# A change to a kernel

A Trainium2 kernel in raw Bass. Each change is traced through the code before it is run; then its result is given, and at the end why.

## The inputs

From the reference program:

~~~python
kernel_name = 'mk_flamingo_gated_d2_seqx_r8_1e4a97'
~~~

The reference program's inputs, by name, type and shape:

~~~text
x: float32 [16, 256, 128]
ctx_1024: float32 [16, 64, 128]
mask_BxS2_if1: int32 [16, 64]
mask_BxS2_ik0: int32 [16, 64]
g_xattn: float32 [2]
g_ffn: float32 [2]
L0_xattn_Wq: float32 [128, 128]
L0_xattn_Wk: float32 [128, 128]
L0_xattn_Wv: float32 [128, 128]
L0_xattn_Wo: float32 [128, 128]
L0_ffn_wqkv: float32 [2, 128, 1536]
L0_ffn_q_scale: float32 [2, 64]
L0_ffn_k_scale: float32 [2, 64]
L0_ffn_wo: float32 [2, 512, 128]
L0_ffn_ln_g: float32 [2, 128]
L0_ffn_ln_b: float32 [2, 128]
L0_ffn_w1: float32 [2, 128, 682]
L0_ffn_b1: float32 [2, 682]
L0_ffn_w2: float32 [2, 341, 128]
L0_ffn_b2: float32 [2, 128]
L1_xattn_Wq: float32 [128, 128]
L1_xattn_bq: float32 [128]
L1_xattn_Wk: float32 [128, 128]
L1_xattn_bk: float32 [128]
L1_xattn_Wv: float32 [128, 128]
L1_xattn_bv: float32 [128]
L1_xattn_Wfc: float32 [128, 128]
L1_xattn_bfc: float32 [128]
L1_ffn_router_w: float32 [8, 128]
L1_ffn_w1: float32 [128, 1536]
L1_ffn_w2: float32 [1536, 128]
~~~

## The kernel

This version passes the check below. Parts that the changes do not touch are left out, as marked.

~~~python
from contextlib import ExitStack
import numpy as np
import concourse.bass as bass
from concourse import mybir
F32 = mybir.dt.float32
F32R = mybir.dt.float32r
BF16 = mybir.dt.bfloat16
I32 = mybir.dt.int32
U32 = mybir.dt.uint32
ALU = mybir.AluOpType
ACT = mybir.ActivationFunctionType
AX_X = mybir.AxisListType.X
P = 128
D = 128
B, S, SC = 16, 256, 64
T = B * S // P
UPS = S // P
XH, XD = 16, 8
XP = XH // 2
HALF = D // 2
LH, LD, WIN = 8, 64, 64
LP = LH // 2
INNER = LH * LD
QK_SCALE = 8
HID = 341
HCH = [128, 128, 85]
EW = [128] * 4 + [256] * 4
E = len(EW)
# ... lines 29 to 34 stand in the diff
    half = np.arange(0, LD, 2, dtype=f)
    inv = f(1.0) / np.power(f(10000.0), half / f(LD))
    t = np.arange(S, dtype=f)
    fr = t[:, None] * inv[None, :]
    fr = np.concatenate([fr, fr], -1)
    base = (half + f(0.4 * LD)) / f(1.4 * LD)
    power = (t - f(S // 2)) / f(WIN // 2)
    sc = np.power(base[None, :], power[:, None])
    sc = np.concatenate([sc, sc], -1).astype(f)
    cos, sin = np.cos(fr).astype(f), np.sin(fr).astype(f)
    sgn = np.concatenate([-np.ones(LD // 2, f), np.ones(LD // 2, f)])
    c = np.stack([cos * sc * f(QK_SCALE), cos / sc], 1)
    s = np.stack([sin * sc * sgn * f(QK_SCALE), sin / sc * sgn], 1)
    lay = lambda a: a.reshape(UPS, P, 2, LD).transpose(1, 0, 2, 3).reshape(P, -1).astype(f)
    return lay(c), lay(s)
def constants():
    f = np.float32
    p = np.arange(P)
    cos, sin = position_tables()
    own = (p[:, None] % HALF // XD == np.arange(XH // 2)[None, :]).astype(f)
    tri = np.zeros((P, P), f)
    tri[HALF, :] = 1
    tri[HALF + 1:, 0:WIN - 1] = np.eye(WIN - 1)
    k = np.arange(SC)
    causal = np.zeros((P, SC), f)
    causal[HALF + 1:] = np.where(k[None, :] > k[:SC - 1, None], AWAY, 0)
    half = (p[:, None] // SC == np.arange(2)[None, :]).astype(f)
    iota = np.broadcast_to(np.arange(E, dtype=f), (P, E))
    c32 = np.concatenate([np.eye(P, dtype=f), own, half, iota, cos, sin, tri, causal], 1)
    x, q = p // WIN, p % WIN
    m = np.zeros((P, UPS, 2, WIN), f)
    k = np.arange(WIN)
    for u in range(UPS):
        for w in (2 * u, 2 * u + 1):
# ... lines 69 to 75 stand in the diff
    return (w, w - 1 if w else None) if w % 2 == 0 else (w - 1, w)
def after(eng, sem, count):
    if count > 0:
        eng.wait_ge(sem, count)
def settle(eng, totals):
    for sem, count in totals:
        eng.wait_ge(sem, count)
class Shared:
    def __init__(self, nc, a, out, ctx):
        self.nc, self.a, self.out, self.ctx = nc, a, out, ctx
        def sb(name, cols, dt=F32, rows=P):
            return ctx.enter_context(nc.sbuf_tensor(name, [rows, cols], dt))
        self.x, self.y, self.y2 = sb("x", T * D), sb("y", T * D), sb("y2", T * D)
        self.c32 = sb("c32", a["c32"].shape[1])
        self.c16 = sb("c16", a["c16"].shape[1], BF16)
        c32, c16 = self.c32, self.c16
        self.ident = c32[:, 0:P]
        o, nt = P, UPS * 2 * LD
        self.own = c32[:, o:o + XH // 2]
# ... lines 95 to 118 left out
        self.wqkv, self.lwo = sb("wqkv", 3 * INNER), sb("lwo", LP * D)
        self.scl = sb("scl", 4 * LD)
# ... lines 121 to 126 left out
    def sem(self, name):
        return self.ctx.enter_context(self.nc.semaphore(name))
# ... lines 129 to 140 left out
class Phase:
# ... lines 142 to 147 left out
    def many(self, label, n, cols, dt=F32):
        return [self.sb(f"{label}{i}", cols, dt) for i in range(n)]
# ... lines 150 to 153 left out
def load_attention_weights(sp, g, l):
# ... lines 155 to 158 left out
    for i, name in enumerate(("L0_ffn_q_scale", "L0_ffn_k_scale")):
        v = a[name][l]
        sp.dma_start(g.scl[:, LD * i:LD * i + LD], v.partition_broadcast(P)).then_inc(g.s_aw, 16)
        lo = 2 * LD + LD * i
        sp.dma_start(g.scl[:, lo:lo + LD // 2], v[LD // 2:LD].partition_broadcast(P)).then_inc(g.s_aw, 16)
        sp.dma_start(g.scl[:, lo + LD // 2:lo + LD], v[0:LD // 2].partition_broadcast(P)).then_inc(g.s_aw, 16)
def load_mlp_weights(sp, g, l):
    a, bias = g.a, g.a["L0_ffn_b1"][l]
# ... lines 167 to 169 left out
    for c, k in enumerate(HCH):
        sp.dma_start(g.mw2[0:k, D * c:D * c + D], a["L0_ffn_w2"][l][P * c:P * c + k, :]).then_inc(g.s_mw, 16)
        sp.dma_start(g.vec[0:k, 2 + c:3 + c], col(bias[P * c:P * c + k])).then_inc(g.s_mw, 16)
        sp.dma_start(g.vec[0:k, 5 + c:6 + c], col(bias[HID + P * c:HID + P * c + k])).then_inc(g.s_mw, 16)
# ... lines 174 to 180 left out
class Norm:
    def __init__(self, g, name):
        self.g = g
        self.s_st, self.s_rs, self.s_nm = (g.sem(f"{name}_{i}") for i in ("stats", "rstd", "norm"))
# ... lines 185 to 195 left out
    def norm(self, v, k, t, dst, src):
        v.wait_ge(self.s_rs, 2 * k + 2)
        v.tensor_scalar(dst, src, t[:, 6:7], t[:, 9:10], ALU.subtract, ALU.mult).then_inc(self.s_nm, 1)
    def totals(self, k):
        return [(self.s_st, 2 * k), (self.s_rs, 2 * k), (self.s_nm, k)]
class Setup(Phase):
    def __init__(self, g):
        super().__init__(g, "c")
        self.s_w, self.s_mask, self.s_load, self.s_clear, self.s_tanh, self.s_c16, self.s_k, self.s_ks, self.s_kl, self.s_md, \
            self.s_vp, self.s_ve = (g.sem(f"c_{i}") for i in ("w", "mask", "load", "clear", "tanh", "c16", "k", "ks", "kl", "md",
# ... lines 206 to 210 left out
        self.maski, self.maskf = self.many("maski", 2, B * SC, I32), self.many("maskf", 2, B * SC)
# ... lines 212 to 232 left out
    def scalar(self, act):
# ... lines 234 to 252 left out
        for l in range(2):
            for i in range(2):
                act.wait_ge(self.s_k, 2 * l + i + 1)
                act.activation(g.kT[l][:, B * SC * i:B * SC * i + B * SC], self.ps_k[i][:, :], ACT.Identity,
                               bias=g.bk[:, i:i + 1] if l else 0.0).then_inc(self.s_ks, 1)
# ... lines 258 to 285 left out
    def vector(self, v):
# ... lines 287 to 292 left out
        for n in range(B):
            v.wait_ge(self.s_vp, n + 1)
            v.tensor_tensor(tok(g.vall[0], n), self.ps_v[n % 4][:, 0:D], g.maskc[:, n:n + 1].broadcast_to([P, D]), ALU.mult)\
# ... lines 296 to 299 left out
        for l in range(2):
            v.tensor_copy(self.maskf[l][:, :], self.maski[l][:, :]).then_inc(self.s_md, 1)
            v.wait_ge(self.s_md, 3 + 2 * l)
            v.tensor_scalar(g.padrow[l][HALF:HALF + 1, :], self.maskf[l][HALF:HALF + 1, :], 0.0, -1e10 * XD ** 0.5 if l else PADDED,
                            ALU.is_equal, ALU.mult).then_inc(self.s_md, 1)
# ... lines 305 to 309 left out
        v.tensor_tensor(kT, kT, self.maskf[1][:, :].unsqueeze(1).broadcast_to([P, 2, B * SC]), ALU.mult).then_inc(self.s_md, 1)
# ... lines 311 to 316 left out
class Cross(Phase):
    def __init__(self, g, first=None):
        super().__init__(g, "x")
        self.signals = first.signals if first else [g.sem(f"x_{i}") for i in (
            "z", "h", "hc", "q", "qc", "kb", "pr", "cr", "qr", "vb", "s", "e", "t", "tc", "o", "oc", "w", "up", "sm",
            "ot", "on", "nt", "nc")]
        self.s_z, self.s_h, self.s_hc, self.s_q, self.s_qc, self.s_kb, self.s_pr, self.s_cr, self.s_qr, self.s_vb, self.s_s, \
            self.s_e, self.s_t, self.s_tc, self.s_o, self.s_oc, self.s_w, self.s_up, self.s_sm, self.s_ot, self.s_on, \
            self.s_nt, self.s_nc = self.signals
        self.ln, self.ly = (first.ln, first.ly) if first else (Norm(g, "x_ln"), Norm(g, "x_ly"))
    def begin(self, l):
        self.room(l)
        self.st, self.st2, self.stat = self.many("st", 2, 16), self.many("st2", 2, 16), self.many("stat", 2, 2 * XH)
        self.h, self.hT = self.many("h", 2, D), self.many("hT", 2, D)
        self.qhh, self.qlm = self.many("qhh", 2, 2 * P, F32R), self.many("qlm", 2, 2 * P, F32R)
        self.e, self.eT = self.many("e", 2, XH * SC), self.many("eT", 2, XH * SC)
        self.od = self.many("od", 2, 2 * P)
        self.on, self.onT = self.many("on", 2, D), self.many("onT", 2, D)
        self.khl, self.khm = self.many("khl", 2, XH * SC, F32R), self.many("khm", 2, XH * SC, F32R)
        self.vpair = self.many("vpair", 2, XP * 32)
        self.ps_s, self.ps_t = self.bank("ps_s", 2), self.bank("ps_t", 2)
        self.ps_x, self.ps_q, self.ps_o, self.ps_w = (self.bank(f"ps{i}") for i in range(4))
        self.close()
    def totals(self, l):
# ... lines 341 to 343 left out
        done += [(s, k) for s in (self.s_h, self.s_hc, self.s_q, self.s_qc, self.s_qr, self.s_s, self.s_e, self.s_t,
                                  self.s_tc, self.s_o, self.s_oc, self.s_w, self.s_up, self.s_ot, self.s_nt, self.s_nc)]
# ... lines 346 to 352 left out
    def tensor(self, pe, l):
        g, ps_s, ps_t, ps_o, ps_w = self.g, self.ps_s, self.ps_t, self.ps_o, self.ps_w
        for s in range(T + 9):
# ... lines 356 to 364 left out
            if 0 <= n < T:
# ... lines 366 to 368 left out
                pe.transpose(self.ps_x[:, 0:P], self.h[n % 2][:, :], g.ident).then_inc(self.s_h, 1)
            n = s - 3
            if 0 <= n < T:
                k = T * l + n
                pe.wait_ge(self.s_hc, k + 1)
                after(pe, self.s_qc, k)
# ... lines 375 to 379 left out
            if 0 <= n < T:
                k = T * l + n
                pe.wait_ge(self.s_oc, k + 1)
# ... lines 383 to 386 left out
            if 0 <= n < T:
                k, b = T * l + n, n // 2
                pe.wait_ge(self.s_qc, k + 1)
# ... lines 390 to 395 left out
                for i in range(2):
                    dst, at, half = ps_s[:, 512 * i:512 * i + 512], slice(512 * i, 512 * i + 512), slice(P * i, P * i + P)
                    pe.matmul(dst, self.qhh[n % 2][:, half], self.khl[b % 2][:, at], start=True, stop=False)
                    m = pe.matmul(dst, self.qlm[n % 2][0:rows, half], self.khm[b % 2][0:rows, at], start=False, stop=True)
# ... lines 400 to 407 left out
            if 0 <= n < T:
                k = T * l + n
                pe.wait_ge(self.s_e, k + 1)
# ... lines 411 to 415 left out
            if 0 <= n < T:
# ... lines 417 to 420 left out
                for pair in range(XP):
                    r, j = divmod(pair, 4)
                    m = pe.matmul(ps_o[32 * j:32 * j + 32, P * r:P * r + P], self.vpair[b % 2][:, 32 * pair:32 * pair + 32],
                                  self.eT[n % 2][:, P * pair:P * pair + P], start=True, stop=True)
                m.then_inc(self.s_o, 1)
    def scalar(self, act, l):
        g, ps_o, ps_w = self.g, self.ps_o, self.ps_w
        for s in range(T + 9):
            n = s - 5
            if 0 <= n < T:
                act.wait_ge(self.s_sm, 2 * (T * l + n) + 2)
                act.activation(self.e[n % 2][:, :], self.e[n % 2][:, :], ACT.Exp, scale=XD ** -0.5).then_inc(self.s_e, 1)
            n = s - 2
            if 0 <= n < T:
                k = T * l + n
                act.wait_ge(self.s_h, k + 1)
                after(act, self.s_q, k - 1)
                act.activation(self.hT[n % 2][:, :], self.ps_x[:, 0:P], ACT.Copy).then_inc(self.s_hc, 1)
            n = s - 3
            if 0 <= n < T:
# ... lines 441 to 443 left out
                for i in range(2 if l else 1):
                    at = slice(P * i, P * i + P) if l else slice(0, 2 * P)
                    q = act.activation(self.qhh[n % 2][:, at], self.ps_q[:, at], ACT.Identity, bias=g.bq[:, i:i + 1] if l else 0.0)
                q.then_inc(self.s_qc, 1)
            n = s - 2
            if 0 <= n < T and n % 2 == 0:
# ... lines 450 to 452 left out
                act.activation(self.khm[b % 2][HALF:HALF + 1, :].rearrange("p (h k) -> p h k", k=SC),
                               g.padrow[l][HALF:HALF + 1, SC * b:SC * b + SC].unsqueeze(1).broadcast_to([1, XH, SC]), ACT.Copy)\
                    .then_inc(self.s_pr, 1)
            n = s - 8
            if 0 <= n < T:
# ... lines 458 to 460 left out
                act.activation(self.onT[n % 2][:, :], ps_w[:, P:2 * P], ACT.Copy).then_inc(self.s_nc, 1)
            n = s - 5
            if 0 <= n < T:
                k = T * l + n
                act.wait_ge(self.s_t, k + 1)
                after(act, self.s_o, k - 1)
                act.activation(self.eT[n % 2][:, :], self.ps_t[:, :], ACT.Copy).then_inc(self.s_tc, 1)
            n = s - 6
            if 0 <= n < T:
                k = T * l + n
                act.wait_ge(self.s_o, k + 1)
                after(act, self.s_ot, k - 1)
                act.activation(self.od[n % 2][:, :], ps_o[:, 0:2 * P], ACT.Copy).then_inc(self.s_oc, 1)
    def vector(self, v, l):
        g, ps_s, ps_o, ps_w = self.g, self.ps_s, self.ps_o, self.ps_w
        for t in self.qlm:
            v.tensor_copy(t[HALF:P, :].rearrange("p (i t) -> p i t", i=2), g.tri[HALF:P, :].unsqueeze(1).broadcast_to([HALF, 2, P]))\
                .then_inc(self.s_cr, 1)
        for t in self.khm:
            v.tensor_copy(t[HALF:P, :].rearrange("p (h k) -> p h k", k=SC), g.causal[HALF:P, :].unsqueeze(1).broadcast_to([HALF, XH, SC]))\
                .then_inc(self.s_cr, 1)
        for s in range(T + (9 if l else 11)):
            n = s - 9
            if 0 <= n < T:
                v.wait_ge(self.s_w, T * l + n + 1)
                v.scalar_tensor_tensor(out=tok(g.x, n), in0=ps_w[:, 0:D], scalar=g.tg[:, l:l + 1], in1=tok(g.x, n),
                                       op0=ALU.mult, op1=ALU.add).then_inc(self.s_up, 1)
            n = s - 7
            if 0 <= n < T:
# ... lines 490 to 493 left out
                inv = self.stat[n % 2][:, XH:2 * XH].rearrange("p (r e) -> p r e", e=2)
                v.reciprocal(inv, o4[:, :, 16:18]).then_inc(self.s_on, 1)
                v.wait_ge(self.s_on, 2 * k + 1)
                v.tensor_tensor(self.on[n % 2][:, :].rearrange("p (r e d) -> p r e d", e=2, d=XD),
                                o4[:, :, 0:16].rearrange("p r (e d) -> p r e d", e=2),
                                inv.unsqueeze(3).broadcast_to([P, XP, 2, XD]), ALU.mult).then_inc(self.s_on, 1)
            n = s
            if 0 <= n < T:
                self.ln.stats(v, T * l + n, self.st[n % 2], tok(g.x, n))
            n = s - 1
            if 0 <= n < T:
                after(v, self.s_h, T * l + n - 1)
                self.ln.norm(v, T * l + n, self.st[n % 2], self.h[n % 2][:, :], tok(g.x, n))
            n = s - 3
            if 0 <= n < T:
                k = T * l + n
                v.wait_ge(self.s_qc, k + 1)
                after(v, self.s_s, k - 1)
                up = slice(0, HALF)
                if l:
                    for i in range(2):
                        at = slice(P * i, P * i + P)
# ... lines 516 to 528 left out
            if 0 <= n < T:
                k = T * l + n
                v.wait_ge(self.s_s, k + 1)
                sc = ps_s[:, :].rearrange("p (h k) -> p h k", k=SC)
                v.tensor_reduce(self.stat[n % 2][:, 0:XH], sc, AX_X, ALU.max, negate=True).then_inc(self.s_sm, 1)
                v.wait_ge(self.s_sm, 2 * k + 1)
                after(v, self.s_t, k - 1)
                v.tensor_tensor(self.e[n % 2][:, :].rearrange("p (h k) -> p h k", k=SC), sc,
                                self.stat[n % 2][:, 0:XH].unsqueeze(2).broadcast_to([P, XH, SC]), ALU.add).then_inc(self.s_sm, 1)
    def gpsimd(self, p, l):
# ... lines 539 to 543 left out
        if l:
            for t in self.vpair:
                p.tensor_copy(t[:, :].rearrange("p (r c) -> p r c", c=32)[:, :, 16:18],
                              g.halves.unsqueeze(1).broadcast_to([P, XP, 2])).then_inc(self.s_z, 1)
            p.wait_ge(self.s_z, 6)
        for s in range(T + (4 if l else 10)):
# ... lines 550 to 553 left out
            if 0 <= n < T:
                self.ln.rstd(p, T * l + n, self.st[n % 2])
            n = s - 2
            if 0 <= n < T and n % 2 == 0:
                k, b = T * l + n, n // 2
                after(p, self.s_s, k - 2)
                for blk, rows in ((self.khl, P), (self.khm, HALF)):
                    src = g.kT[l][0:rows, :].rearrange("p (i n) -> p i n", i=2)[:, :, SC * b:SC * b + SC]
                    for i in range(2):
                        m = p.tensor_tensor(blk[b % 2][0:rows, 512 * i:512 * i + 512].rearrange("p (h k) -> p h k", k=SC),
                                            src[:, i, :].unsqueeze(1).broadcast_to([rows, XH // 2, SC]),
                                            g.own[0:rows, :].unsqueeze(2).broadcast_to([rows, XH // 2, SC]), ALU.mult)
# ... lines 566 to 568 left out
            if 0 <= n < T and n % 2 == 0:
                k, b = T * l + n, n // 2
                base = 3 * (T // 2) + 2 * b if l else 3 * b
                after(p, self.s_o, k - 2)
# ... lines 573 to 580 left out
                if not l:
                    p.tensor_tensor(self.vpair[b % 2][:, :].rearrange("p (r c) -> p r c", c=32)[:, :, 16:18],
                                    g.halves.unsqueeze(1).broadcast_to([P, XP, 2]),
                                    g.maskc[:, b:b + 1].unsqueeze(2).broadcast_to([P, XP, 2]), ALU.mult).then_inc(self.s_vb, 1)
def load_shifted(sp, h, s_d, src, n, k):
    r = n % UNROLL
    sp.dma_start(h[r][:, 0:64], src[:, D * n:D * n + 64]).then_inc(s_d[r], 16)
    sp.dma_start(h[r][1:P, 64:D], src[0:P - 1, D * n + 64:D * n + D]).then_inc(s_d[r], 16)
    if n % 2:
        sp.dma_start(h[r][0:1, 64:D], src[P - 1:P, D * n - 64:D * n]).then_inc(s_d[r], 16)
def landed(k):
    return (48 if k % 2 else 32) * (k // UNROLL + 1)
class Local(Phase):
    def __init__(self, g, first=None):
        super().__init__(g, "a")
        self.signals = first.signals if first else [g.sem(f"a_{i}") for i in (
            "tab", "z", "h", "hc", "vc", "t", "kc", "s", "en", "et", "o", "oc", "y", "yc", "qk", "v", "sq", "r", "ss", "n",
            "hr", "wh", "wr", "nq", "qc", "mx", "e", "ec")]
        self.s_tab, self.s_z, self.s_h, self.s_hc, self.s_vc, self.s_t, self.s_kc, self.s_s, self.s_en, self.s_et, self.s_o, \
# ... lines 600 to 606 stand in the diff
        self.rtab = self.sb("rtab", 2 * nt)
        self.h = self.many("h", UNROLL, D)
        self.hT, self.hTr = self.many("hT", UNROLL, D, F32R), self.many("hTr", UNROLL, D, F32R)
# ... lines 610 to 616 stand in the diff
        self.e, self.eT = self.many("e", 2, LP * 2 * P), self.many("eT", 2, LP * 2 * P)
        self.oT = self.many("oT", 2, INNER)
        self.ps_qk, self.ps_s, self.ps_t = self.bank("ps_qk", 2), self.bank("ps_s", 2), self.bank("ps_t", 2)
        self.ps_a, self.ps_b = self.bank("ps_a"), self.bank("ps_b")
        self.close()
# ... lines 622 to 639 stand in the diff
        pe.matmul(dst, h[:, :], self.wqr[:, lo:lo + 512], start=False, stop=False)
        return pe.matmul(dst, hr[:, :], self.wqh[:, lo:lo + 512], start=False, stop=True)
    def scores(self, pe, pair, e, x, u, b):
        rows, at = slice(LD * e, LD * e + LD), P * (LP * e + pair)
        ky = self.kTr[b % 2][rows, S * pair:S * pair + S].rearrange("p (w k) -> p w k", k=WIN)
        own, other = local_keys(2 * u + x)
        if other is None:
            ky = ky[:, own:own + 1, :].broadcast_to([LD, 2, WIN])
        elif other < own:
            ky = ky[:, other:own + 1, :][:, ::-1, :]
        else:
            ky = ky[:, own:other + 1, :]
        dst = self.ps_s[WIN * x:WIN * x + WIN, at:at + P].rearrange("p (w k) -> p w k", k=WIN)
        return pe.matmul(dst, self.qT[u][rows, P * pair + WIN * x:P * pair + WIN * x + WIN], ky, start=False, stop=(pair == LP - 1))
    def tensor(self, pe, l):
        g, ps_s, ps_t, ps_a, ps_b = self.g, self.ps_s, self.ps_t, self.ps_a, self.ps_b
        pe.wait_ge(self.s_wh, l + 1)
        pe.wait_ge(self.s_wr, l + 1)
        for s in range(T + 8):
            n = s - 5
            if 0 <= n < T:
                k, u, b = T * l + n, n % 2, n // 2
                pe.wait_ge(self.s_qc, k + 1)
                pe.wait_ge(self.s_kc, k + 1)
                after(pe, self.s_e, 8 * k)
                for e in range(2):
                    pe.matmul(ps_s[:, 512 * e:512 * e + 512], g.ident16, g.lmask[:, u, :].unsqueeze(1).broadcast_to([P, LP, P]),
                              start=True, stop=False)
                for pair in range(LP):
                    for e in range(2):
                        for x in range(2):
                            m = self.scores(pe, pair, e, x, u, b)
                m.then_inc(self.s_s, 1)
            n = s - 1
            if 0 <= n < T:
                k = T * l + n
                pe.wait_ge(self.s_d[n % UNROLL], landed(k))
                after(pe, self.s_hc, k)
                after(pe, self.s_hr, k)
                after(pe, self.s_yc, k - 7)
                pe.transpose(ps_a[:, 0:P], self.h[n % UNROLL][:, :], g.ident).then_inc(self.s_h, 1)
            n = s - 6
            if 0 <= n < T:
                k = T * l + n
                pe.wait_ge(self.s_en, k + 1)
                pe.wait_ge(self.s_qc, min(k + 2, T * l + T))
                pe.wait_ge(self.s_kc, min(k + 2, T * l + T))
                for i in range(2 * LP):
                    m = pe.transpose(ps_t[:, P * i:P * i + P], self.e[n % 2][:, P * i:P * i + P], g.ident)
                m.then_inc(self.s_et, 1)
            n = s - 7
            if 0 <= n < T:
# ... lines 692 to 699 stand in the diff
                    for x in range(2):
                        vv = self.vx[b % 2] if 2 * u + x == 2 else self.vt[n % UNROLL]
                        for e in range(2):
                            at = P * (LP * e + pair) + WIN * x
                            m = pe.matmul(ps_b[LD * e:LD * e + LD, P * pair + WIN * x:P * pair + WIN * x + WIN],
                                          vv[:, P * pair + LD * e:P * pair + LD * e + LD],
                                          self.eT[u][:, at:at + WIN], start=True, stop=True)
                m.then_inc(self.s_o, 1)
# ... lines 708 to 716 stand in the diff
            if 0 <= n < T:
                k = T * l + n
                pe.wait_ge(self.s_hc, k + 1)
                pe.wait_ge(self.s_hr, k + 1)
                after(pe, self.s_r, 4 * k)
                after(pe, self.s_sq, 2 * k)
                for i in range(2):
                    self.project_h(pe, self.ps_qk[:, 512 * i:512 * i + 512], n, 512 * i).then_inc(self.s_qk, 1)
            n = s - 8
            if 0 <= n < T:
                k = T * l + n
                pe.wait_ge(self.s_oc, k + 1)
                after(pe, self.s_yc, k)
                pe.wait_ge(self.s_hc, min(k + 8, T * l + T))
                pe.wait_ge(self.s_hr, min(k + 8, T * l + T))
                for pair in range(LP):
                    m = pe.matmul(ps_a[:, 0:D], self.oT[n % 2][:, P * pair:P * pair + P], g.lwo[:, D * pair:D * pair + D],
                                  start=(pair == 0), stop=(pair == LP - 1))
                m.then_inc(self.s_y, 1)
            n = s - 4
            if 0 <= n < T:
                k = T * l + n
                after(pe, self.s_vc, k)
                after(pe, self.s_oc, k - 2)
                self.project_h(pe, ps_b[:, :], n, 1024).then_inc(self.s_v, 1)
    def scalar(self, act, l):
# ... lines 743 to 749 stand in the diff
                act.wait_ge(self.s_h, k + 1)
                after(act, self.s_v, k - UNROLL + 1)
                act.activation(self.hT[n % UNROLL][:, :], self.ps_a[:, 0:P], ACT.Copy).then_inc(self.s_hc, 1)
            n = s - 6
            if 0 <= n < T:
                k = T * l + n
                act.wait_ge(self.s_et, k + 1)
                after(act, self.s_o, k - 1)
# ... lines 758 to 769 stand in the diff
                after(act, self.s_ss, k)
                act.wait_ge(self.s_qk, 2 * k + 1)
                act.activation(self.sq[:, 0:INNER], self.ps_qk[:, 0:INNER], ACT.Square).then_inc(self.s_sq, 1)
            n = s - 4
            if 0 <= n < T:
                k, u, b = T * l + n, n % 2, n // 2
                act.wait_ge(self.s_t, k + 1)
                after(act, self.s_s, k - 1)
                act.activation(self.kTr[b % 2][:, :].rearrange("p (r t) -> p r t", t=S)[:, :, P * u:P * u + P],
                               ps_t[:, 512:1024].rearrange("p (r t) -> p r t", t=P), ACT.Copy).then_inc(self.s_kc, 1)
            n = s - 2
            if 0 <= n < T:
                k = T * l + n
                act.wait_ge(self.s_qk, 2 * k + 2)
                act.activation(self.sq[:, INNER:], self.ps_qk[:, INNER:], ACT.Square).then_inc(self.s_sq, 1)
            n = s - 4
            if 0 <= n < T:
# ... lines 787 to 803 stand in the diff
        v.wait_ge(g.s_aw, g.n_aw * (l + 1))
        for u in range(UPS):
            for i, src in enumerate((g.cos_t, g.sin_t)):
                w = 2 * LD
                v.tensor_tensor(self.rtab[:, nt * i + w * u:nt * i + w * u + w], src[:, w * u:w * u + w],
                                g.scl[:, w * i:w * i + w], ALU.mult).then_inc(self.s_tab, 1)
        v.wait_ge(self.s_tab, 4 * (l + 1))
        v.wait_ge(self.s_z, 2 * (l + 1))
        v.wait_ge(self.s_wh, l + 1)
        v.tensor_tensor(self.wqr[:, :], g.wqkv[:, :], self.wqh[:, :], ALU.subtract).then_inc(self.s_wr, 1)
        for s in range(T + 8):
# ... lines 815 to 843 stand in the diff
                v.wait_ge(self.s_r, 4 * k + 4)
                v.tensor_tensor(r, r, self.rot2[:, 0:INNER], ALU.add).then_inc(self.s_nq, 1)
            n = s - 4
            if 0 <= n < T:
                k = T * l + n
                v.wait_ge(self.s_t, k + 1)
                after(v, self.s_s, k - 1)
# ... lines 851 to 857 stand in the diff
            if 0 <= n < T:
                k, u = T * l + n, n % 2
                after(v, self.s_n, 4 * (k - 1) + 1)
                after(v, self.s_nq, k)
                after(v, self.s_t, k - 1)
                for i in range(2):
                    v.wait_ge(self.s_sq, 2 * k + i + 1)
                    at = slice(INNER * i, INNER * i + INNER)
                    qk, out1, out2 = (t[:, at].rearrange("p (h d) -> p h d", d=LD) for t in (ps_qk, self.rot[u], self.rot2))
                    lo = 2 * LD * u + LD * i
                    cos_, sin_ = self.rtab[:, lo:lo + LD], self.rtab[:, nt + lo:nt + lo + LD]
                    v.tensor_tensor(out1, qk, cos_.unsqueeze(1).broadcast_to([P, LH, LD]), ALU.mult).then_inc(self.s_r, 1)
                    swapped = qk.rearrange("p h (o d) -> p h o d", o=2)[:, :, ::-1, :]
                    v.tensor_tensor(out2.rearrange("p h (o d) -> p h o d", o=2), swapped,
                                    sin_.rearrange("p (o d) -> p o d", o=2).unsqueeze(1).broadcast_to([P, LH, 2, LD // 2]),
                                    ALU.mult).then_inc(self.s_r, 1)
            n = s - 8
            if 0 <= n < T:
                v.wait_ge(self.s_y, T * l + n + 1)
                v.tensor_tensor(tok(g.y2, n), self.ps_a[:, 0:D], tok(g.y, n), ALU.add).then_inc(self.s_yc, 1)
    def gpsimd(self, p, l):
        g = self.g
        for t in self.h[::UPS]:
            p.memset(t[0:1, 64:D], 0.0).then_inc(self.s_z, 1)
# ... lines 882 to 905 stand in the diff
        super().__init__(g, "f")
        self.signals = first.signals if first else [g.sem(f"f_{i}") for i in (
            "z", "t", "hc", "g", "a", "y", "yc", "gl", "ac", "up")]
        self.s_z, self.s_t, self.s_hc, self.s_g, self.s_a, self.s_y, self.s_yc, self.s_gl, self.s_ac, self.s_up = self.signals
        self.s_d = first.s_d if first else [g.sem(f"f_d{i}") for i in range(UNROLL)]
        self.ln = first.ln if first else Norm(g, "f_ln")
    def begin(self, l):
        self.room(l)
        self.h, self.hn, self.hT = self.many("h", UNROLL, D), self.many("hn", 2, D), self.many("hT", 2, D)
        self.st = self.many("st", 2, 16)
        self.gl, self.act, self.yo = self.many("gl", 2, 3 * P), self.many("act", 2, 3 * P), self.many("yo", 2, D)
        self.ps_x, self.ps_y = [self.bank(f"ps_x{i}") for i in range(2)], [self.bank(f"ps_y{i}") for i in range(2)]
        self.ps_a, self.ps_g = [self.bank(f"ps_a{i}") for i in range(2)], [self.bank(f"ps_g{i}") for i in range(2)]
        self.close()
    def totals(self, l):
        k = T * (l + 1)
        done = [(self.s_z, 4 * (l + 1)), (self.s_gl, 3 * k), (self.s_ac, 3 * k)] + ([(self.s_up, T)] if l else [])
        done += [(s, landed(k - UNROLL + r)) for r, s in enumerate(self.s_d)]
        done += [(s, k) for s in (self.s_t, self.s_hc, self.s_g, self.s_a, self.s_y, self.s_yc)]
        return done + self.ln.totals(k)
    def sync(self, sp, l):
        sp.wait_ge(self.s_z, 4 * l + 2)
        for n in range(T):
            k = T * l + n
            after(sp, self.ln.s_nm, k - UNROLL + 1)
            load_shifted(sp, self.h, self.s_d, self.g.y2, n, k)
    def tensor(self, pe, l):
        g = self.g
        pe.wait_ge(g.s_mw, g.n_mw * (l + 1))
        for s in range(T + 7):
# ... lines 936 to 942 left out
            if 0 <= n < T:
# ... lines 944 to 950 left out
                m.then_inc(self.s_y, 1)
# ... lines 952 to 965 left out
    def scalar(self, act, l):
        g = self.g
        act.wait_ge(g.s_mw, g.n_mw * (l + 1))
        for s in range(T + 5):
            n = s - 4
            if 0 <= n < T:
# ... lines 972 to 975 left out
                act.activation(self.hT[u][:, :], self.ps_x[u][:, 0:P], ACT.Identity, bias=g.vec[:, 1:2], scale=g.vec[:, 0:1])\
                    .then_inc(self.s_hc, 1)
            n = s - 5
            if 0 <= n < T:
# ... lines 980 to 982 left out
                for c, w in enumerate(HCH):
                    act.activation(self.gl[u][0:w, P * c:P * c + P], self.ps_g[u][0:w, P * c:P * c + P], ACT.Gelu,
                                   bias=g.vec[0:w, 5 + c:6 + c]).then_inc(self.s_gl, 1)
    def vector(self, v, l):
# ... lines 987 to 989 left out
        for s in range(T + 9):
            n = s - 6
            if 0 <= n < T:
# ... lines 993 to 995 left out
                after(v, self.s_y, k - 1)
                for c, w in enumerate(HCH):
                    at = slice(P * c, P * c + P)
                    v.scalar_tensor_tensor(out=self.act[u][0:w, at], in0=self.ps_a[u][0:w, at], scalar=g.vec[0:w, 2 + c:3 + c],
                                           in1=self.gl[u][0:w, at], op0=ALU.add, op1=ALU.mult).then_inc(self.s_ac, 1)
            n = s - 3
            if 0 <= n < T:
                after(v, self.s_t, T * l + n - 1)
                self.ln.norm(v, T * l + n, self.st[n % 2], self.hn[n % 2][:, :], self.h[n % UNROLL][:, :])
            n = s - 9
            if l and 0 <= n < T:
                v.wait_ge(self.s_yc, T + n + 1)
                v.scalar_tensor_tensor(out=tok(g.x, n), in0=self.yo[n % 2][:, :], scalar=g.tg[:, 2:3], in1=tok(g.x, n),
                                       op0=ALU.mult, op1=ALU.add).then_inc(self.s_up, 1)
            n = s - 8
            if 0 <= n < T:
                v.wait_ge(self.s_y, T * l + n + 1)
# ... lines 1013 to 1017 left out
            if 0 <= n < T:
                k = T * l + n
                v.wait_ge(self.s_d[n % UNROLL], landed(k))
                self.ln.stats(v, k, self.st[n % 2], self.h[n % UNROLL][:, :])
    def gpsimd(self, p, l):
# ... lines 1023 to 1026 left out
        for n in range(T):
            self.ln.rstd(p, T * l + n, self.st[n % 2])
class Experts(Phase):
    def __init__(self, g):
        super().__init__(g, "m")
        self.s_t, self.s_hc, self.s_r, self.s_p, self.s_y, self.s_up, self.s_h, self.s_re, self.s_sq, self.s_top, self.s_comb, \
            self.s_yw, self.s_out = (g.sem(f"m_{i}") for i in (
                "t", "hc", "r", "p", "y", "up", "h", "re", "sq", "top", "comb", "yw", "out"))
        self.ln = Norm(g, "m_ln")
        self.room()
        self.h, self.hT, self.st = self.many("h", 2, D), self.many("hT", 2, D), self.many("st", 2, 16)
        self.rt, self.ri = self.many("rt", 2, 64), self.many("ri", 2, E, U32)
        self.up, self.yw, self.ys = self.many("up", 2, CH * P), self.many("yw", 2, E * D), self.many("ys", 2, D)
# ... lines 1040 to 1048 left out
    def tensor(self, pe):
        g = self.g
        pe.wait_ge(g.s_ew, 48)
        for s in range(T + 4):
# ... lines 1053 to 1058 left out
            if 0 <= n < T:
                pe.wait_ge(self.s_hc, n + 1)
                after(pe, self.s_p, n)
                pe.matmul(self.ps_r[:, 0:E], self.hT[n % 2][:, :], g.rw[:, :], start=True, stop=True).then_inc(self.s_r, 1)
                for b in range(CH // 4):
# ... lines 1064 to 1068 left out
                    m.then_inc(self.s_h, 1)
            n = s - 4
            if 0 <= n < T:
                pe.wait_ge(self.s_sq, 3 * n + 3)
# ... lines 1073 to 1079 left out
                m.then_inc(self.s_y, 1)
    def scalar(self, act):
        for s in range(T + 3):
            n = s - 2
            if 0 <= n < T:
                act.wait_ge(self.s_t, n + 1)
                after(act, self.s_r, n - 1)
                after(act, self.s_h, 3 * (n - 1))
                act.activation(self.hT[n % 2][:, :], self.ps_x[:, 0:P], ACT.Copy).then_inc(self.s_hc, 1)
            n = s - 3
            if 0 <= n < T:
                up = self.up[n % 2]
                act.wait_ge(self.s_r, n + 1)
                after(act, self.s_top, 6 * (n - 1))
                act.activation(self.rt[n % 2][:, 0:E], self.ps_r[:, 0:E], ACT.Sigmoid).then_inc(self.s_p, 1)
                after(act, self.s_y, n - 1)
                for b in range(CH // 4):
                    act.wait_ge(self.s_h, 3 * n + b + 1)
                    act.activation(up[:, 512 * b:512 * b + 512], self.ps_h[b][:, :], ACT.Relu).then_inc(self.s_re, 1)
                for b in range(CH // 4):
                    act.wait_ge(self.s_re, 3 * n + b + 1)
                    r = up[:, 512 * b:512 * b + 512]
                    act.activation(r, r, ACT.Square).then_inc(self.s_sq, 1)
    def vector(self, v):
        g = self.g
        for s in range(T + 5):
# ... lines 1106 to 1108 left out
            if later:
                v.wait_ge(self.s_comb, 4 * n + 4)
                v.wait_ge(self.s_y, n + 1)
                v.tensor_tensor(self.yw[n % 2][:, :].rearrange("p (e d) -> p e d", d=D),
                                self.ps_y[:, :].rearrange("p (e d) -> p e d", d=D),
                                rt[:, 40:48].unsqueeze(2).broadcast_to([P, E, D]), ALU.mult).then_inc(self.s_yw, 1)
# ... lines 1115 to 1118 left out
            if s < T:
                self.ln.stats(v, s, self.st[s % 2], tok(g.x, s))
# ... lines 1121 to 1123 left out
            if later:
                v.wait_ge(self.s_yw, 2 * n + 1)
                v.reduce_sum(self.ys[n % 2][:, :], self.yw[n % 2][:, :].rearrange("p (e d) -> p d e", d=D), axis=AX_X)\
# ... lines 1127 to 1130 left out
            if 0 <= s - 1 < T:
                m = s - 1
                after(v, self.s_t, m - 1)
                self.ln.norm(v, m, self.st[m % 2], self.h[m % 2][:, :], tok(g.x, m))
# ... lines 1135 to 1137 left out
            if later:
                v.wait_ge(self.s_yw, 2 * n + 2)
                v.scalar_tensor_tensor(out=tok(g.x, n), in0=self.ys[n % 2][:, :], scalar=g.tg[:, 3:4], in1=tok(g.x, n),
                                       op0=ALU.mult, op1=ALU.add).then_inc(self.s_up, 1)
# ... lines 1142 to 1146 left out
    def gpsimd(self, p):
        g = self.g
        for s in range(T + 4):
            if s < T:
                self.ln.rstd(p, s, self.st[s % 2])
            n = s - 4
            if 0 <= n < T:
                t = self.rt[n % 2]
                p.wait_ge(self.s_top, 6 * n + 6)
                p.tensor_scalar(t[:, 20:22], t[:, 8:10], t[:, 19:20], None, ALU.mult).then_inc(self.s_comb, 1)
                p.wait_ge(self.s_comb, 4 * n + 1)
                p.tensor_scalar(t[:, 24:32], g.iota, t[:, 16:17], t[:, 20:21], ALU.is_equal, ALU.mult).then_inc(self.s_comb, 1)
                p.wait_ge(self.s_comb, 4 * n + 2)
                p.tensor_scalar(t[:, 32:40], g.iota, t[:, 17:18], t[:, 21:22], ALU.is_equal, ALU.mult).then_inc(self.s_comb, 1)
# ... lines 1161 to 1270 left out
def kernel(**inputs):
# ... lines 1272 to 1274 left out
    arrays = {n: np.ascontiguousarray(inputs[n]) for n in _AS_IS}
    arrays.update({n: np.ascontiguousarray(np.asarray(inputs[m]).T) for n, m in _TRANSPOSED.items()})
    arrays["ctxT"] = np.ascontiguousarray(np.asarray(inputs["ctx_1024"]).reshape(B * SC, D).T)
    arrays["mask0T"] = np.ascontiguousarray(np.asarray(inputs["mask_BxS2_if1"]).T)
# ... lines 1279 to 1288 left out
~~~

## The check

Each version is built for the chip and then run in the instruction-level simulator with its race detector on. The run must end, and the outputs must be finite and agree with the reference within bounds. A version can fail by a data race, a semaphore race, a deadlock, NaN or inf, wrong values, a read of memory that it has not written, or a refusal by the build. The simulator fills memory that was never written with NaN and refuses most reads of bytes that still belong to an earlier tile.

## Change 1, to the kernel above

~~~diff
--- before.py
+++ after.py
@@ -29,6 +29,7 @@
 CH = sum(EW) // P
 UNROLL = 4
 AWAY = -2.0e38
+LOCAL_AWAY = -1.0e24
 PADDED = -1.0e38
 def position_tables():
     f = np.float32
@@ -69,7 +70,7 @@
             for slot, kw in enumerate(local_keys(w)):
                 rel = None if kw is None else k[None, :] + (kw - w) * WIN - q[:, None]
                 bad = np.ones((P, WIN), bool) if rel is None else (rel > 0) | (rel < -WIN)
-                m[:, u, slot] = np.where((x == w % 2)[:, None], np.where(bad, AWAY, 0), m[:, u, slot])
+                m[:, u, slot] = np.where((x == w % 2)[:, None], np.where(bad, LOCAL_AWAY, 0), m[:, u, slot])
     c16 = np.concatenate([np.eye(P, dtype=f), m.reshape(P, -1)], 1)
     return np.ascontiguousarray(c32), np.ascontiguousarray(c16.astype(f))
 def local_keys(w):
@@ -600,7 +601,7 @@
             self.s_oc, self.s_y, self.s_yc, self.s_qk, self.s_v, self.s_sq, self.s_r, self.s_ss, self.s_n, self.s_hr, \
             self.s_wh, self.s_wr, self.s_nq, self.s_qc, self.s_mx, self.s_e, self.s_ec = self.signals
         self.s_d = first.s_d if first else [g.sem(f"a_d{i}") for i in range(UNROLL)]
-        self.s_vx = first.s_vx if first else [g.sem(f"a_vx{i}") for i in range(2)]
+        self.s_vx = first.s_vx if first else [g.sem(f"a_vx{i}") for i in range(4)]
     def begin(self, l):
         self.room(l)
         nt = UPS * 2 * LD
@@ -610,7 +611,7 @@
         self.wqh, self.wqr = self.sb("wqh", 3 * INNER, F32R), self.sb("wqr", 3 * INNER, F32R)
         self.sq = self.sb("sq", 2 * INNER)
         self.rot, self.rot2 = self.many("rot", 2, 2 * INNER), self.sb("rot2", 2 * INNER)
-        self.stat = self.many("stat", 2, 64)
+        self.stat = self.many("stat", 4, 64)
         self.qT = self.many("qT", 2, LP * P)
         self.kTr = self.many("kTr", 2, LP * S)
         self.vt, self.vx = self.many("vt", UNROLL, INNER), self.many("vx", 2, INNER)
@@ -622,18 +623,26 @@
     def totals(self, l):
         k = T * (l + 1)
         done = [(self.s_tab, 4 * (l + 1)), (self.s_z, 2 * (l + 1)), (self.s_wh, l + 1), (self.s_wr, l + 1), (self.s_qk, 2 * k),
-                (self.s_sq, 2 * k), (self.s_r, 4 * k), (self.s_n, 4 * k), (self.s_qc, k), (self.s_mx, 2 * k),
-                (self.s_e, 8 * k), (self.s_vx[0], k // 2), (self.s_vx[1], k // 2)]
+                (self.s_sq, 2 * k), (self.s_r, 4 * k), (self.s_n, 4 * k), (self.s_qc, k), (self.s_mx, 3 * k),
+                (self.s_e, 8 * k), *((x, 4 * k) for x in self.s_vx)]
         done += [(s, landed(k - UNROLL + r)) for r, s in enumerate(self.s_d)]
         return done + [(s, k) for s in (self.s_h, self.s_hc, self.s_vc, self.s_t, self.s_kc, self.s_s, self.s_en, self.s_et,
                                         self.s_o, self.s_oc, self.s_y, self.s_yc, self.s_v, self.s_ss, self.s_hr, self.s_nq,
                                         self.s_ec)]
     def sync(self, sp, l):
         sp.wait_ge(self.s_z, 2 * l + 2)
-        for n in range(T):
-            k = T * l + n
-            after(sp, self.s_h, k - UNROLL + 1)
-            load_shifted(sp, self.h, self.s_d, self.g.y, n, k)
+        for s in range(T + 5):
+            n = s
+            if 0 <= n < T:
+                k = T * l + n
+                after(sp, self.s_h, k - UNROLL + 1)
+                load_shifted(sp, self.h, self.s_d, self.g.y, n, k)
+            n = s - 5
+            if 0 <= n < T:
+                k, half = T * l + n, slice(0, WIN) if n % 2 else slice(WIN, P)
+                sp.wait_ge(self.s_vc, k + 1)
+                after(sp, self.s_o, k - 3 if n % 2 else k - 2)
+                sp.dma_start(self.vx[n // 2 % 2][half, :], self.vt[n % UNROLL][half, :]).then_inc(self.s_vx[n % 4], 16)
     def project_h(self, pe, dst, n, lo):
         h, hr = self.hT[n % UNROLL], self.hTr[n % UNROLL]
         pe.matmul(dst, h[:, :], self.wqh[:, lo:lo + 512], start=True, stop=False)
@@ -692,8 +701,8 @@
                 k, u, b = T * l + n, n % 2, n // 2
                 pe.wait_ge(self.s_ec, k + 1)
                 if u:
-                    pe.wait_ge(self.s_vx[0], k // 2 + 1)
-                    pe.wait_ge(self.s_vx[1], k // 2 + 1)
+                    pe.wait_ge(self.s_vx[n % 4 - 1], 16 * (k // 4 + 1))
+                    pe.wait_ge(self.s_vx[n % 4], 16 * (k // 4 + 1))
                 after(pe, self.s_oc, k)
                 pe.wait_ge(self.s_vc, min(k + 3, T * l + T))
                 for pair in range(LP):
@@ -708,9 +717,11 @@
             n = s - 4
             if 0 <= n < T:
                 k = T * l + n
-                pe.wait_ge(self.s_n, 4 * k + 4)
+                pe.wait_ge(self.s_nq, k + 1)
                 after(pe, self.s_ec, k - 1)
                 for i in range(2 * LP):
+                    if i == LP:
+                        pe.wait_ge(self.s_n, 4 * k + 4)
                     m = pe.transpose(ps_t[:, P * i:P * i + P], self.rot[n % 2][:, P * i:P * i + P], g.ident)
                 m.then_inc(self.s_t, 1)
             n = s - 2
@@ -743,7 +754,7 @@
         g, ps_t, ps_b = self.g, self.ps_t, self.ps_b
         act.wait_ge(g.s_aw, g.n_aw * (l + 1))
         act.activation(self.wqh[:, :], g.wqkv[:, :], ACT.Copy).then_inc(self.s_wh, 1)
-        for s in range(T + 6):
+        for s in range(T + 7):
             n = s - 1
             if 0 <= n < T:
                 k = T * l + n
@@ -758,12 +769,21 @@
                 act.activation(self.eT[n % 2][:, :], ps_t[:, :], ACT.Copy).then_inc(self.s_ec, 1)
             n = s - 5
             if 0 <= n < T:
-                k, stat = T * l + n, self.stat[n % 2]
-                act.wait_ge(self.s_mx, 2 * k + 1)
+                k, stat = T * l + n, self.stat[n % 4]
+                act.wait_ge(self.s_mx, 3 * k + 2)
                 after(act, self.s_et, k - 1)
-                for i in range(2 * LP):
-                    act.activation(self.e[n % 2][:, P * i:P * i + P], self.ps_s[:, P * i:P * i + P], ACT.Exp,
-                                   bias=stat[:, i:i + 1], accum_out=stat[:, 8 + i:9 + i]).then_inc(self.s_e, 1)
+                for e in range(2):
+                    for pair in range(LP):
+                        i, h = LP * e + pair, 48 + 2 * pair + e
+                        act.activation(self.e[n % 2][:, P * i:P * i + P], self.ps_s[:, P * i:P * i + P], ACT.Exp,
+                                       bias=stat[:, 24 + i:25 + i], scale=stat[:, h:h + 1], accum_out=stat[:, 8 + i:9 + i])\
+                            .then_inc(self.s_e, 1)
+            n = s - 7
+            if 0 <= n < T:
+                k = T * l + n
+                act.wait_ge(self.s_o, k + 1)
+                after(act, self.s_y, k - 1)
+                act.activation(self.oT[n % 2][:, :], ps_b[:, :], ACT.Copy).then_inc(self.s_oc, 1)
             n = s - 2
             if 0 <= n < T:
                 k = T * l + n
@@ -787,17 +807,8 @@
                 k, u, b = T * l + n, n % 2, n // 2
                 act.wait_ge(self.s_v, k + 1)
                 after(act, self.s_o, k - 3)
-                if u:
-                    act.activation(self.vx[b % 2][0:WIN, :], ps_b[0:WIN, :], ACT.Copy).then_inc(self.s_vx[1], 1)
-                else:
-                    after(act, self.s_vx[0], k // 2 - 1)
+                after(act, self.s_vx[n % 4], 16 * (k // 4))
                 act.activation(self.vt[n % UNROLL][:, :], ps_b[:, :], ACT.Copy).then_inc(self.s_vc, 1)
-            n = s - 5
-            if 0 <= n < T and n % 2 == 0:
-                k, b = T * l + n, n // 2
-                act.wait_ge(self.s_vc, k + 1)
-                after(act, self.s_o, k - 2)
-                act.activation(self.vx[b % 2][WIN:P, :], self.vt[n % UNROLL][WIN:P, :], ACT.Copy).then_inc(self.s_vx[0], 1)
     def vector(self, v, l):
         g, ps_s, ps_t, ps_qk = self.g, self.ps_s, self.ps_t, self.ps_qk
         nt = UPS * 2 * LD
@@ -815,29 +826,28 @@
             n = s - 3
             if 0 <= n < T:
                 k = T * l + n
-                after(v, self.s_n, 4 * (k - 1))
+                after(v, self.s_n, 4 * (k - 3))
                 v.wait_ge(self.s_sq, 2 * k + 2)
-                v.reduce_sum(self.stat[n % 2][:, 32:48], self.sq[:, :].rearrange("p (h d) -> p h d", d=LD), axis=AX_X)\
+                v.reduce_sum(self.stat[n % 4][:, 32:48], self.sq[:, :].rearrange("p (h d) -> p h d", d=LD), axis=AX_X)\
                     .then_inc(self.s_ss, 1)
             n = s - 5
             if 0 <= n < T:
                 k = T * l + n
                 v.wait_ge(self.s_s, k + 1)
                 after(v, self.s_en, k - 1)
-                v.tensor_reduce(self.stat[n % 2][:, 0:8], ps_s[:, :].rearrange("p (r k) -> p r k", k=P), AX_X, ALU.max,
+                v.tensor_reduce(self.stat[n % 4][:, 0:8], ps_s[:, :].rearrange("p (r k) -> p r k", k=P), AX_X, ALU.max,
                                 negate=True).then_inc(self.s_mx, 1)
+                v.wait_ge(self.s_mx, 3 * k + 1)
+                v.wait_ge(self.s_n, 4 * k + 3)
+                st = self.stat[n % 4]
+                v.tensor_tensor(st[:, 24:32].rearrange("p (e r) -> p e r", e=2), st[:, 0:8].rearrange("p (e r) -> p e r", e=2),
+                                st[:, 48:56].rearrange("p (r e) -> p e r", e=2), ALU.mult).then_inc(self.s_mx, 1)
             n = s - 1
             if 0 <= n < T:
                 k, r = T * l + n, n % UNROLL
                 v.wait_ge(self.s_hc, k + 1)
                 after(v, self.s_v, k - UNROLL + 1)
                 v.tensor_tensor(self.hTr[r][:, :], self.ps_a[:, 0:P], self.hT[r][:, :], ALU.subtract).then_inc(self.s_hr, 1)
-            n = s - 7
-            if 0 <= n < T:
-                k = T * l + n
-                v.wait_ge(self.s_o, k + 1)
-                after(v, self.s_y, k - 1)
-                v.tensor_copy(self.oT[n % 2][:, :], self.ps_b[:, :]).then_inc(self.s_oc, 1)
             n = s - 3
             if 0 <= n < T:
                 k, r = T * l + n, self.rot[n % 2][:, 0:INNER]
@@ -851,7 +861,7 @@
                 v.tensor_copy(self.qT[n % 2][:, :], ps_t[:, 0:512]).then_inc(self.s_qc, 1)
             n = s - 5
             if 0 <= n < T:
-                k, stat = T * l + n, self.stat[n % 2]
+                k, stat = T * l + n, self.stat[n % 4]
                 v.wait_ge(self.s_e, 8 * k + 8)
                 v.reciprocal(stat[:, 16:24], stat[:, 8:16]).then_inc(self.s_mx, 1)
             n = s - 2
@@ -882,24 +892,24 @@
         for s in range(T + 5):
             n = s - 3
             if 0 <= n < T:
-                k, t = T * l + n, self.stat[n % 2]
+                k, t = T * l + n, self.stat[n % 4]
                 r = self.rot[n % 2][:, INNER:]
                 p.wait_ge(self.s_r, 4 * k + 4)
                 p.tensor_tensor(r, r, self.rot2[:, INNER:], ALU.add).then_inc(self.s_n, 1)
                 p.wait_ge(self.s_ss, k + 1)
+                after(p, self.s_e, 8 * (k - 3))
                 p.tensor_scalar(t[:, 32:48], t[:, 32:48], 1e-24, None, ALU.max).then_inc(self.s_n, 1)
                 p.wait_ge(self.s_n, 4 * k + 2)
                 p.tensor_tensor(t[:, 48:64], t[:, 32:48], g.neg_half.broadcast_to([P, 16]), ALU.pow).then_inc(self.s_n, 1)
                 p.wait_ge(self.s_n, 4 * k + 3)
-                p.wait_ge(self.s_nq, k + 1)
-                r = self.rot[n % 2][:, :].rearrange("p (h d) -> p h d", d=LD)
-                p.tensor_tensor(r, r, t[:, 48:64].unsqueeze(2).broadcast_to([P, 16, LD]), ALU.mult).then_inc(self.s_n, 1)
+                r = r.rearrange("p (h d) -> p h d", d=LD)
+                p.tensor_tensor(r, r, t[:, 56:64].unsqueeze(2).broadcast_to([P, LH, LD]), ALU.mult).then_inc(self.s_n, 1)
             n = s - 5
             if 0 <= n < T:
                 k = T * l + n
-                p.wait_ge(self.s_mx, 2 * k + 2)
+                p.wait_ge(self.s_mx, 3 * k + 3)
                 e3 = self.e[n % 2][:, :].rearrange("p (r k) -> p r k", k=P)
-                p.tensor_tensor(e3, e3, self.stat[n % 2][:, 16:24].unsqueeze(2).broadcast_to([P, 8, P]), ALU.mult)\
+                p.tensor_tensor(e3, e3, self.stat[n % 4][:, 16:24].unsqueeze(2).broadcast_to([P, 8, P]), ALU.mult)\
                     .then_inc(self.s_en, 1)
 class Mlp(Phase):
     def __init__(self, g, first=None):
~~~

### Trace

1. Hunks in order.
 - `LOCAL_AWAY = -1.0e24` is new, and the local mask in `c16` uses it.
 - `s_vx` grows from 2 semaphores to 4, and `stat` from 2 to 4 buffers of 64 columns.
 - `totals`: `s_mx` becomes 3k and each `s_vx` 4k.
 - `sync`: the loop runs to T+5, and a DMA copies half of `vt[n % UNROLL]` into `vx[n // 2 % 2]`.
 - PE: new `s_vx` waits before output matmuls; q transposes wait `s_nq`, k transposes `s_n`.
 - Scalar: Exp takes `scale=stat[:, h:h+1]` and bias from 24:32; the `oT` copy arrives; the `vx` copies leave; the loop runs to T+7.
 - Vector: `stat` index is n%4, a new multiply writes 24:32, the `oT` copy leaves.
 - GpSimd: only the k half is normalised, `s_nq` wait removed, `after(p, self.s_e, 8*(k-3))` added.

2. Mathematics. Is q's normaliser applied to the right head? PE writes `ps_s` block i = LP*e+pair, from qT rows LD*e of transpose `pair`, which is head 2*pair+e. Exp uses h = 48+2*pair+e. The multiply reads 48:56 as "(r e) -> e r", so output e*4+r holds head 2r+e, paired with the negated max at e*4+r. For e=1, pair=2: i=6, h=53, head 5. The scores' partition is the query token (`WIN*x`), and so is stat's. The factor is positive, so max commutes with it and bias is -max*scale. K keeps heads 56:64, eight heads over 512 columns. The mapping holds.

3. Does the mask still work when scaled? pow gives at most (1e-24)^-0.5 = 1e12, so the masked term reaches at most 1e36 in magnitude, finite in fp32. With ordinary norms it is around -1e22 or lower, and Exp gives 0. Each query has an unmasked key (rel = 0), so the max is an ordinary score. -2e38 would have overflowed for a factor above about 1.7; the new constant removes that. bf16 holds 1e24, and 0 * -1e24 in the identity matmul is 0.

4. Stat lifetimes, tile n against n-4.
 - 32:48: the reduction waits `s_n >= 4(k-3)`, all GpSimd work of k-4 on these columns.
 - 48:56: read by the vector multiply and by Exp of k-4. GpSimd waits `s_e >= 8(k-3)`, that tile's eighth Exp; Exp waited for `s_mx` after the multiply.
 - 24:32: rewritten by vector after its own wait on `s_e >= 8(k-4)+8`.
 - 8:16: Exp waits `s_mx >= 3k+2`, above the reciprocal's 3(k-4)+3.
 - 16:24: `after(v, self.s_en, k - 1)` covers GpSimd's read.
 Reads after writes: the multiply waits `s_mx >= 3k+1` and `s_n >= 4k+3`. Can `s_n` 4k+3 be met without the pow? The fourth operation itself waits for 4k+3, and pow waits for 4k+2, so no. Reciprocal is 3k+3, which GpSimd awaits. At k=63 the final value is 192 = 3*64, matching totals.

5. Removed GpSimd `s_nq` wait. The remaining multiply touches `rot[:, INNER:]` only, written by the add that 4k+3 includes. The q half is written on vector, and PE waits `s_nq >= k+1` before transposes 0..3, then `s_n >= 4k+4` before transposes 4..7. The next writer of `rot[u]` waits `s_t >= k-1`, which is tile k-2's transposes and so includes both waits. `rot2` upper half still has `s_n` 4(k-1)+1.

6. The vx DMA: contents. Window 2 has `local_keys(2)` = (2, 1), so vx rows 0:64 need window 2, the odd tile's first half, and rows 64:128 window 1, the even tile's second half. `half` is slice(0,WIN) for odd and slice(WIN,P) for even. Same partitions in source and destination, both fp32.

7. The vx DMA: counts. n=0..3 raise s_vx[0..3] to 16; n=4 raises s_vx[0] to 32. PE at n=1 waits s_vx[0], s_vx[1] >= 16*(0+1); at n=7, s_vx[2], s_vx[3] >= 32; at l=1, n=1, k=33, >= 144 with 128 already there. Total per layer is 8*16 = 128 = 4*32. Could two DMAs on one semaphore overlap, the hazard the Trainium skill's DMA page warns of for a shared semaphore? DMA n waits `s_vc >= k+1`; that ACT copy first waits `s_vx[n%4] >= 16*(k//4)`, i.e. DMA n-4 in full. They never overlap. That same wait protects vt from being overwritten while DMA n-4 reads it; PE's reads of it are guarded by `s_o >= k-3`.

8. vx overwrite. The last reader of vx[b%2] is the odd tile of pair b-2. For odd n that is n-4, count k-3; for even n it is n-3, count k-2. Both are in the code. At the phase end, totals name all four semaphores at 4k.

9. Does the SP queue now stall loads into a cycle? At SP step s, load s needs `s_h` of s-4; vx of s-5 needs vc of s-5 and at most the output of tile s-8. Both belong to engine step s-1, whose PE part needs load s-2 at most, already issued. PE's output at step s (tile s-7) needs vx issued at SP step s-2. For the end, s=T+4 handles n=T-1, needed by PE at T+6. No cycle.

10. oT on ACT. Step s runs hc(s-1), ec(s-6), Exp(s-5), oc(s-7), squares, kc(s-4), vc(s-4). oc needs o(s-7), for which PE needs ec(s-7), the vx DMAs, oc of s-8 and vc of s-5, all earlier. It also needs y of s-9, PE step s-1. PE's v(s-4) needs oc count s-6, which ACT issues before it waits for v(s-4). y(s-8) needs oc(s-8). Exp(s-5) needs vector's multiply, which needs scores (first in PE's step) and GpSimd's pow from step s-2; that GpSimd step follows en(s-8). No cycle. T+7 reaches n=T-1.

11. Banks. `ps_b` is read only by ACT now; PE rewrites it after `s_oc >= k` and vc count k+3 for o, and after vc and `s_oc >= k-2` for v. `ps_t`'s early q transposes still follow `s_ec >= k-1`; the prior q/k copies are covered by the tile's `qc`/`kc` waits at scores and et (for n=1 by scores of n=0). `ps_s`: scores wait `s_e >= 8k`, and Exp follows the max of its tile.

12. Removed vector waits on `s_o` and `s_y`: the remaining vector writes have own guards: qT `s_s`, hTr `s_v`, rot `s_t`, y2 after `s_y`.

13. Legality. Exp with [P,1] scale and bias is the form ACTIVATE allows. The new multiply has SBUF inputs both starting at partition 0. Space grows 512 bytes per partition; the total cannot be formed since `room` and other buffers are left out. Two more semaphores stay inside the 256 on the core, of which some are reserved, by the visible lists.

14. Weighing. No fault was found. The riskiest new access is the DMA reading `vt[n % UNROLL]` while ACT may reuse it, closed by `after(act, self.s_vx[n % 4], 16 * (k // 4))`. The remaining doubts are the unseen space total and unseen driver lines. The version is expected to pass.

Verdict before the run: it passes the check (chance of passing: 88 in 100).

### Result

The version passed the check.

## Why change 1 passed

A near version failed with a semaphore race:

~~~text
SemaphoreRace: PE (I-5194) waits for semaphore $176 a_vx0 >= 224, which can be met by SP (I-309) (incremented it to 224) and also by SP (I-315) (incremented it to 240): on hardware the wait may pass after either.
~~~

From that version to this one:

~~~diff
--- before.py
+++ after.py
@@ -602,5 +602,5 @@
             self.s_wh, self.s_wr, self.s_nq, self.s_qc, self.s_mx, self.s_e, self.s_ec = self.signals
         self.s_d = first.s_d if first else [g.sem(f"a_d{i}") for i in range(UNROLL)]
-        self.s_vx = first.s_vx if first else [g.sem(f"a_vx{i}") for i in range(2)]
+        self.s_vx = first.s_vx if first else [g.sem(f"a_vx{i}") for i in range(4)]
     def begin(self, l):
         self.room(l)
@@ -625,5 +625,5 @@
         done = [(self.s_tab, 4 * (l + 1)), (self.s_z, 2 * (l + 1)), (self.s_wh, l + 1), (self.s_wr, l + 1), (self.s_qk, 2 * k),
                 (self.s_sq, 2 * k), (self.s_r, 4 * k), (self.s_n, 4 * k), (self.s_qc, k), (self.s_mx, 3 * k),
-                (self.s_e, 8 * k), (self.s_vx[0], 8 * k), (self.s_vx[1], 8 * k)]
+                (self.s_e, 8 * k), *((x, 4 * k) for x in self.s_vx)]
         done += [(s, landed(k - UNROLL + r)) for r, s in enumerate(self.s_d)]
         return done + [(s, k) for s in (self.s_h, self.s_hc, self.s_vc, self.s_t, self.s_kc, self.s_s, self.s_en, self.s_et,
@@ -643,5 +643,5 @@
                 sp.wait_ge(self.s_vc, k + 1)
                 after(sp, self.s_o, k - 3 if n % 2 else k - 2)
-                sp.dma_start(self.vx[n // 2 % 2][half, :], self.vt[n % UNROLL][half, :]).then_inc(self.s_vx[n % 2], 16)
+                sp.dma_start(self.vx[n // 2 % 2][half, :], self.vt[n % UNROLL][half, :]).then_inc(self.s_vx[n % 4], 16)
     def project_h(self, pe, dst, n, lo):
         h, hr = self.hT[n % UNROLL], self.hTr[n % UNROLL]
@@ -702,6 +702,6 @@
                 pe.wait_ge(self.s_ec, k + 1)
                 if u:
-                    pe.wait_ge(self.s_vx[0], 16 * (k // 2 + 1))
-                    pe.wait_ge(self.s_vx[1], 16 * (k // 2 + 1))
+                    pe.wait_ge(self.s_vx[n % 4 - 1], 16 * (k // 4 + 1))
+                    pe.wait_ge(self.s_vx[n % 4], 16 * (k // 4 + 1))
                 after(pe, self.s_oc, k)
                 pe.wait_ge(self.s_vc, min(k + 3, T * l + T))
@@ -808,5 +808,5 @@
                 act.wait_ge(self.s_v, k + 1)
                 after(act, self.s_o, k - 3)
-                after(act, self.s_vx[u], 16 * (k // 2 - 1))
+                after(act, self.s_vx[n % 4], 16 * (k // 4))
                 act.activation(self.vt[n % UNROLL][:, :], ps_b[:, :], ACT.Copy).then_inc(self.s_vc, 1)
     def vector(self, v, l):
~~~

The place most likely to break is the pair of half copies into `vx`, which now run as DMAs. A DMA adds 16 to its semaphore as up to 16 engines finish independently. The Trainium skill's DMA page warns that with two DMAs in flight on one semaphore, a later one's increments can fill an earlier one's count.

The near version used `self.s_vx[n % 2]`. At k=27, PE waited for `16 * (k // 2 + 1)` = 224 on `a_vx0`, meant for tile 26, the 14th even copy. Tile 28's copy raises it to 240. It waits only for `s_o` at 26 (tile 25's output) and for its own `s_vc`. The ACT copy behind that needed `16 * (k // 2 - 1)` = 208, tile 24. Nothing put tile 28's DMA after tile 26's or after PE's wait, as the message says.

With `n % 4`, tile 26 uses `s_vx[2]`, and PE waits for 112. The next user, tile 30, starts after `s_vc`, whose ACT copy waits `after(act, self.s_vx[n % 4], 16 * (k // 4))` = 112. It also waits for `s_o` at 28, tile 27's output, which lies behind PE's wait. Odd tile 31 waits for `s_o` at 28 too.

On a chip. No chip run of this version is shown, and a pass in the simulator leaves that open.

The trace in hindsight. The forecast was right. Step 7 decided it: it named the shared-semaphore hazard and showed that copy n-4 has landed before copy n starts. That order is enough by itself; PE's wait also precedes the next increment, by the `s_o` counts k-3 and k-2 in step 8. Step 3's masked size of "around -1e22 or lower" for ordinary norms was an estimate, though its 1e36 bound holds. The space and driver doubts of steps 13 and 14 rested on left-out lines; the pass settles them for the build and the simulator.

To carry over. When a compute copy becomes a DMA counted on a rotating semaphore, check for each wait that the next DMA on that semaphore starts only after the earlier DMA has landed or the wait has passed; if buffers allow two in flight and a wait counts only the first, separate semaphores or a wait that puts the next DMA in that order will serve.
